# A change to a kernel

A Trainium2 kernel in raw Bass. Each change is traced through the code before it is run; then its result is given, and at the end why.

## The inputs

From the reference program:

~~~python
kernel_name = 'mk_gnn_preln_d4_gnn_r64_8ecb8f'
~~~

The reference program's inputs, by name, type and shape:

~~~text
x: float32 [100000, 96]
src: int32 [25000]
dst: int32 [25000]
edge_attr_17: float32 [25000, 17]
edge_attr_4: float32 [25000, 4]
edge_attr_96: float32 [25000, 96]
L1_gnn_W1: float32 [96, 17]
L1_gnn_b1: float32 [96]
L1_gnn_W2: float32 [96, 96]
L1_gnn_b2: float32 [96]
L1_gnn_Ws: float32 [96, 96]
L1_gnn_bs: float32 [96]
L1_gnn_Wn: float32 [96, 96]
L1_gnn_bn: float32 [96]
L2_gnn_W_node: float32 [96, 96]
L2_gnn_b_node: float32 [96]
L2_gnn_g_node: float32 [96]
L2_gnn_beta_node: float32 [96]
L2_gnn_W_edge: float32 [4, 96]
L2_gnn_b_edge: float32 [96]
L2_gnn_g_edge: float32 [96]
L2_gnn_beta_edge: float32 [96]
L2_gnn_W_msg: float32 [288, 96]
L2_gnn_b_msg: float32 [96]
L2_gnn_g_msg: float32 [96]
L2_gnn_beta_msg: float32 [96]
L3_gnn_Wq: float32 [96, 96]
L3_gnn_bq: float32 [96]
L3_gnn_Wk: float32 [96, 96]
L3_gnn_bk: float32 [96]
L3_gnn_We: float32 [96, 96]
L3_gnn_be: float32 [96]
L3_gnn_Wv: float32 [96, 96]
L3_gnn_bv: float32 [96]
~~~

## The kernel

This version passes the check below. Parts that the changes do not touch are left out, as marked.

~~~python
from contextlib import ExitStack
import concourse.bass as bass
from concourse import mybir
F32 = mybir.dt.float32
F16 = mybir.dt.float16
I32 = mybir.dt.int32
ALU = mybir.AluOpType
ACT = mybir.ActivationFunctionType
D = 96
EP = 125
GT = 4
GE = GT * EP
# ... lines 13 to 32 left out
    before = me.n if me else 0
# ... lines 34 to 64 left out
        before = me.n if me else 0
# ... lines 66 to 88 left out
def build(nc, A, out):
    N = A["x"].shape[0]
    E = A["src"].shape[0]
# ... lines 92 to 107 left out
    x1 = internal("x1_table", N + GE)
# ... lines 109 to 113 left out
    with ctx:
# ... lines 115 to 130 left out
        def two(name):
            return [sem(f"{name}_even"), sem(f"{name}_odd")]
# ... lines 133 to 171 left out
        x1_ready, agg1_ready, zeros_ready = kept_sem("x1_ready"), kept_sem("agg1_ready"), kept_sem("zeros_ready")
        pool_gate, sp_gate = kept_sem("pool_gate"), kept_sem("sp_gate")
        def seen(pool):
            pool.sem_inc(pool_gate, 1)
        def sp_seen(sp):
            sp.sem_inc(sp_gate, 1)
# ... lines 178 to 208 left out
                act.wait_ge(self.var_ready, n)
                act.activation(self.w[0:P, 5, 0:G], self.w[0:P, 4, 0:G], ACT.Sqrt,
                               bias=eps_col[0:P, :], scale=1.0 / D).then_inc(self.root_ready, 1)
            def invert(self, v, me, n, P, G, rstd=None):
                v.wait_ge(self.root_ready, n)
                me.done(v.reciprocal(self.rstd[0:P, 0:G] if rstd is None else rstd, self.w[0:P, 5, 0:G]))
                me.settle()
        def half_count(at):
            return (R // 2) * at.turn + at.slot // 2 + 1
        def is_item(at, items):
            return not at.fixed or 0 <= at.n < items
        def one_group(groups, g):
            return groups[:, bass.ds(g, 1), :, :].rearrange("p g u k -> p (g u) k")
        def edge_row(src, g):
            return src.rearrange("(a n) -> a n", a=1)[:, bass.ds(g * GE, GE)].to_broadcast([EP, GE])
        keep_groups = keep_rows.rearrange("(g u p) k -> p g u k", u=GT, p=EP)
        e4_groups = A["edge_attr_4"].rearrange("(g u p) k -> p g u k", u=GT, p=EP)
        def per_tile(col, g, shape):
            return col[:, bass.ds(GT * g, GT)].rearrange("p (u a) -> p u a", a=1).to_broadcast(shape)
        def same_target(v, S, ROW, g):
            return v.tensor_tensor(S[:, :, :], ROW[:, :].rearrange("p (u e) -> p u e", u=GT), per_tile(dst_f, g, [EP, GT, EP]), ALU.is_equal)
        def by_tile(p, width=D):
            return p[0:EP, 0:GT * width].rearrange("p (u d) -> p u d", u=GT)
        with ExitStack() as c:
            LC = 4
            LH = HI // LC
            AHEAD0 = 24
            tri = lambda a: a * (a + 1) // 2 * EP
            TRI = tri(GT)
            dnext_row = sb("dnext_row", [TC, 2, EP], I32, c)
            dst_row_i = sb("dst_row_i", [TC, 2, EP], I32, c)
            src_row_i = sb("src_row_i", [TC, 2, EP], I32, c)
            rows_f = sb("rows_f", [TC, 3, 2, EP], c=c)
            key_i = sb("key_i", [TC, 2, 2, EP], I32, c)
            key_h = sb("key_h", [TC, 2, 2, EP], F16, c)
            first_i = sb("first_i", [TC, ET], I32, c)
            first_f = sb("first_f", [TC, ET], c=c)
            dnext_f = sb("dnext_f", [EP, ET], c=c)
            last_f = sb("last_f", [EP, ET], c=c)
            bits_i = sb("bits_i", [EP, 6, ET], I32, c)
            lo_f = sb("lo_f", [EP, ET], c=c)
            hi_f = sb("hi_f", [EP, ET], c=c)
            h_f = sb("h_f", [EP, 2, ET], c=c)
            iota_i = sb("iota_i", [EP, IW], I32, c)
            iota_h = sb("iota_h", [EP, IW], F16, c)
            chunk_i = sb("chunk_i", [NP, LC], I32, c)
            chunk_f = sb("chunk_f", [NP, LC], c=c)
            hot_hi = sb("hot_hi", [EP, 2, HI], F16, c)
            hot_lo = sb("hot_lo", [EP, 2, NP], F16, c)
            zero_h = sb("zero_h", [1, NP + HB], F16, c)
            deg_i = sb("deg_i", [NP, 2, HI], I32, c)
            deg_h = sb("deg_h", [NP, 2, LC, LH], F16, c)
            X = sb("l0_x", [EP, ET, D], c=c)
            KEY = [sb(f"l0_key{k}", [NP, 2, GE], F16, c) for k in range(2)]
            HOT = [sb(f"l0_hot{k}", [NP, 2, LC, GE], F16, c) for k in range(2)]
            found = sb("l0_found", [EP, 2, GT, LH], c=c)
            deg = sb("l0_deg", [EP, 2, GT], c=c)
            cap = [sb(f"l0_cap{k}", [EP, 2, GT], c=c) for k in range(2)]
            sq = [sb(f"l0_sq{k}", [EP, 3, GT], c=c) for k in range(2)]
            inv = [sb(f"l0_inv{k}", [EP, 3, GT], c=c) for k in range(2)]
            mean = [sb(f"l0_mean{k}", [EP, GT], c=c) for k in range(2)]
            st = sb("l0_st", [EP, GT, 6], c=c)
            w = sb("l0_w", [EP, 5, GT], c=c)
            fac = [sb(f"l0_fac{k}", [EP, 3, GT], c=c) for k in range(2)]
            MSG = [sb(f"l0_msg{k}", [EP, GT, D], c=c) for k in range(2)]
            TOT = [sb(f"l0_tot{k}", [EP, GT, D], c=c) for k in range(R)]
            S = [sb(f"l0_same{k}", [EP, TRI], c=c) for k in range(2)]
            ROW = [sb(f"l0_row{k}", [EP, GE], I32, c) for k in range(2)]
            earlier = sb("l0_earlier", [EP, GT, GE], F16, c)
            scrap = sb("l0_scrap", [EP, TRI], F16, c)
            to = [sb(f"l0_to{k}", [EP, GT], I32, c) for k in range(R)]
            spare_i = sb("l0_spare_i", [EP, GT], I32, c)
            spare = sb("l0_spare", [EP, GT], c=c)
            dup = sb("l0_dup", [EP, GT], c=c)
            off = sb("l0_off", [EP, 2, GT], c=c)
            e4 = [sb(f"e4_{k}", [EP, GT, 5], c=c) for k in range(R)]
            e4T = sb("e4T", [5, GE], c=c)
            efs = sb("efs", [D, GE], c=c)
            plook = pb("l0_plook", [NP, GT, 512], c)
            ptot = [pb(f"l0_ptot{k}", [EP, 512], c) for k in range(2)]
            pe4 = pb("pe4", [5, 512], c)
            pef = pb("pef", [D, 512], c)
            s_rows, s_w, s_first, s_keys = sem("rows_loaded"), sem("weights_loaded"), sem("firsts_loaded"), sem("keys_stored")
            s_fill, s_vs, s_const, s_sel, s_join = sem("fills_done"), sem("l0_steps"), sem("consts_ready"), sem("selects_ready"), sem("joins_compared")
            s_cols, s_turned, s_ints, s_keyed = sem("rows_as_floats"), sem("rows_turned"), sem("indices_ready"), sem("keys_ready")
            s_hot, s_deg, s_table = sem("hot_ready"), sem("degrees_added"), sem("degree_table_ready")
            s_key, s_row, s_e4, s_gat = two("l0_key_loaded"), two("l0_row_loaded"), ring_sems("e4_loaded"), ring_sems("l0_gathered")
            s_a, s_look, s_deg2, s_root = sem("l0_hots_ready"), sem("l0_looked_up"), sem("l0_var_ready"), sem("l0_root_ready")
            s_same, s_fac, s_msg, s_sum = sem("l0_same_ready"), sem("l0_factors_ready"), sem("l0_messages_ready"), sem("l0_summed")
            s_tot, s_to, s_sent = sem("l0_totals_ready"), sem("l0_targets_ready"), sem("l0_added")
            s_e4t, s_e4c, s_ef, s_efr, s_efs = sem("e4_turned"), sem("e4_copied"), sem("ef_made"), sem("ef_relu"), sem("ef_counted")
            row = lambda n: A[n].rearrange("(a n) -> a n", a=1)
            turned = lambda n: A[n].rearrange("o i -> i o")
            loads = [
                (Wedge[0:4, :], A["L2_gnn_W_edge"]), (Wedge[4:5, :], row("L2_gnn_b_edge")),
                (W1T[0:17, :], turned("L1_gnn_W1")), (W1T[17:18, :], row("L1_gnn_b1")),
                (W2T[0:D, :], turned("L1_gnn_W2")), (W2T[D:D + 1, :], row("L1_gnn_b2")),
                (WsT[0:D, :], turned("L1_gnn_Ws")), (WsT[D:D + 1, :], row("L1_gnn_bs")),
                (WnT[:, :], turned("L1_gnn_Wn")), (bn_row[D:D + 1, :], row("L1_gnn_bn")),
                (Wnode[0:D, :], A["L2_gnn_W_node"]), (Wnode[D:D + 1, :], row("L2_gnn_b_node")),
                (Wmsg[:, :, :], A["L2_gnn_W_msg"].rearrange("(k i) o -> i k o", k=3)),
                (WkV[0:D, 0:D], A["L3_gnn_Wk"]), (WkV[0:D, D:2 * D], A["L3_gnn_Wv"]),
                (WkV[D:D + 1, 0:D], row("L3_gnn_bk")), (WkV[D:D + 1, D:2 * D], row("L3_gnn_bv")),
                (Wq[0:D, :], A["L3_gnn_Wq"]), (Wq[D:D + 1, :], row("L3_gnn_bq")),
                (We[0:D, :], A["L3_gnn_We"]), (We[D:D + 1, :], row("L3_gnn_be")),
            ] + [(cols[:, k:k + 1], A[n].rearrange("(p a) -> p a", a=1)) for k, n in enumerate(
                ("L2_gnn_b_node", "L2_gnn_g_node", "L2_gnn_beta_node", "L2_gnn_g_edge",
                 "L2_gnn_beta_edge", "L2_gnn_b_msg", "L2_gnn_g_msg", "L2_gnn_beta_msg"))]
            NWE, NW = 16 * 2, 16 * len(loads)
            NROWS = 16 * 4
            half = TC * EP
            PIECES = 16
            piece = N // PIECES
            def tiles_of(n):
                return A[n].rearrange("(h t e) -> t h e", h=2, e=EP)
            def key_group(g):
                return key_table.rearrange("w (a n) -> a w n", a=1)[:, :, bass.ds(g * GE, GE)].to_broadcast([NP, 2, GE])
            with nc.Block() as block:
                @block.sync
                def _(sp):
                    with nc.allow_non_contiguous_dma(reason="small weights, and the first target of every tile, once"):
                        sp.dma_start(src_row_i[:, :, :], tiles_of("src")).then_inc(s_rows, 16)
                        sp.dma_start(dst_row_i[:, :, :], tiles_of("dst")).then_inc(s_rows, 16)
                        sp.wait_ge(s_fill, 1)
                        sp.dma_start(dnext_row[:, 0, :], A["dst"][1:1 + half].rearrange("(t e) -> t e", e=EP)).then_inc(s_rows, 16)
# ... lines 334 to 340 stand in the diff
                        sp.wait_ge(s_keyed, 1)
                        sp.dma_start(key_table.rearrange("w (h t e) -> t w h e", h=2, e=EP)[:, 0], key_h[:, 0, :, :]).then_inc(s_keys, 16)
                        sp.dma_start(key_table.rearrange("w (h t e) -> t w h e", h=2, e=EP)[:, 1], key_h[:, 1, :, :]).then_inc(s_keys, 16)
                        sp.wait_ge(s_keys, 32)
                        def step(at):
                            if is_item(at, GR):
                                free(sp, s_a, at, 2)
                                sp_seen(sp)
                                sp.dma_start(KEY[at.pair()][:, :, :], key_group(at.n)).then_inc(s_key[at.pair()], 16)
                                free(sp, s_same, at, 2)
                                sp_seen(sp)
                                sp.dma_start(ROW[at.pair()][:, :], edge_row(A["src"], at.n)).then_inc(s_row[at.pair()], 16)
                                free(sp, s_e4t, at, R)
                                sp_seen(sp)
                                sp.dma_start(e4[at.slot][:, :, 0:4], one_group(e4_groups, at.n)).then_inc(s_e4[at.slot], 16)
                        pipeline(sp, GR, 0, step)
                        firsts = A["dst"].rearrange("(t e) -> e t", e=EP)[0:1, :]
                        sp.dma_start(first_i[:, :], firsts.to_broadcast([TC, ET])).then_inc(s_first, 16)
                        for o, i in loads[2:]:
                            sp.dma_start(o, i).then_inc(s_w, 16)
                        sp.wait_ge(s_first, 32)
                        sp.wait_ge(s_w, NW)
                @block.gpsimd
                def _(pool):
                    pool.memset(dnext_row[:, :, :], -1).then_inc(s_fill, 1)
                    pool.memset(ident[:, :], 0.0).then_inc(s_fill, 1)
                    pool.memset(tile_sel[:, :, :], 0.0).then_inc(s_fill, 1)
                    pool.memset(earlier[:, :, :], 1.0).then_inc(s_fill, 1)
                    for k in range(R):
                        pool.memset(e4[k][:, :, :], 1.0).then_inc(s_fill, 1)
                    pool.wait_ge(s_fill, 2)
                    pool.affine_select(out=ident[:, :], in_=ident[:, :], compare_op=ALU.not_equal, fill=1.0,
                                       base=0, pattern=[[-1, 128]], channel_multiplier=1).then_inc(s_const, 1)
                    pool.memset(zero_h[:, :], 0.0).then_inc(s_const, 1)
                    pool.iota(iota_i[:, :], pattern=[[1, IW]], base=0, channel_multiplier=0).then_inc(s_const, 1)
                    pool.iota(chunk_i[:, :], pattern=[[NP, LC]], base=0, channel_multiplier=1).then_inc(s_const, 1)
                    pool.iota(spare_i[:, :], pattern=[[EP, GT]], base=N, channel_multiplier=1).then_inc(s_const, 1)
                    pool.memset(eps_col[:, :], LN_EPS).then_inc(s_const, 1)
                    pool.memset(zeros[:, :], 0.0).then_inc(zeros_ready, 1)
                    pool.memset(ones[:, :], 1.0).then_inc(s_const, 1)
                    pool.memset(src_i[:, ET:ET + AHEAD * GT], 0).then_inc(s_const, 1)
                    pool.memset(dst_i[:, ET:ET + AHEAD * GT], 0).then_inc(s_const, 1)
                    pool.memset(end_i[:, ET:ET + AHEAD * GT], 0).then_inc(s_const, 1)
                    pool.wait_ge(s_fill, 4 + R)
                    pool.affine_select(out=earlier[:, :, :], in_=earlier[:, :, :], compare_op=ALU.is_gt, fill=0.0,
                                       base=0, pattern=[[EP, GT], [-1, GE]], channel_multiplier=1).then_inc(s_const, 1)
                    pool.affine_select(out=tile_sel[:, :, :], in_=tile_sel[:, :, :], compare_op=ALU.not_equal, fill=1.0,
                                       base=0, pattern=[[TC, 2], [-1, ET]], channel_multiplier=1).then_inc(s_const, 1)
                    pool.wait_ge(s_ints, 1)
                    seen(pool)
                    def gather(t):
                        g, u = divmod(t, GT)
                        if u == 0 and g >= R:
                            pool.wait_ge(s_gat[g % R], 16 * GT * (g // R))
                            seen(pool)
                        pool.indirect_dma_start(X[:, t, :], None, A["x"], bass.IndirectOffsetOnAxis(ap=dst_i[:, t:t + 1], axis=0)).then_inc(s_gat[g % R], 16)
                    def add(g):
                        pool.wait_ge(s_tot, g + 1)
                        seen(pool)
                        pool.wait_ge(s_to, g + 1)
                        seen(pool)
                        if g:
                            pool.wait_ge(s_sent, 16 * GT * g)
                        else:
                            pool.wait_ge(x1_ready, 16 * (PIECES + 1))
                        seen(pool)
                        for u in range(GT):
                            pool.indirect_dma_start(x1, bass.IndirectOffsetOnAxis(ap=to[g % R][:, u:u + 1], axis=0), TOT[g % R][:, u, :], None,
                                                    compute_op=ALU.add).then_inc(s_sent, 16)
                    begun = AHEAD0 * GT
                    for t in range(begun):
                        gather(t)
                    for g in range(GR):
                        add(g)
                        upto = max(AHEAD0 * GT + -(-(GR - AHEAD0) * GT * (g + 1) // GR), GT * (g + 5))
                        for t in range(begun, min(ET, upto)):
                            gather(t)
                        begun = max(begun, min(ET, upto))
                    pool.wait_ge(s_join, 2)
                    pool.affine_select(out=joins[:, :, :], in_=joins[:, :, :], compare_op=ALU.is_gt, fill=0.0,
                                       base=0, pattern=[[-TC, 2], [1, ET]], channel_multiplier=-1).then_inc(s_sel, 1)
                    pool.wait_ge(s_sent, 16 * GT * GR)
                @block.scalar
# ... lines 424 to 431 stand in the diff
                    def clear(b, n):
                        act.dma_start(full[:, bass.ds(b, n), :], zeros[:, :].rearrange("p (a n) -> p a n", a=1).to_broadcast([NP, n, NG * D])).then_inc(agg1_ready, 16)
                    def step(at):
                        oo = at.back(2)
                        if is_item(oo, GR):
                            ready(act, s_sum, oo)
                            if not (oo.fixed and oo.n < R):
                                act.wait_ge(s_sent, 16 * GT * (oo.n - R + 1))
                            act.activation(TOT[oo.slot][:, :, :], by_tile(ptot[oo.pair()]), ACT.Copy).then_inc(s_tot, 1)
                        o = at.back(1)
                        if is_item(o, GR):
                            k = o.pair()
                            ready(act, s_e4t, o)
                            free(act, s_ef, o, 1)
                            act.activation(e4T[:, :], pe4[:, 0:GE], ACT.Copy).then_inc(s_e4c, 1)
                            ready(act, s_deg2, o)
                            act.activation(inv[k][:, :, :], sq[k][:, :, :], ACT.Sqrt).then_inc(s_root, 1)
                        if is_item(oo, GR):
                            ready(act, s_ef, oo)
                            free(act, s_efs, oo, 1)
                            act.activation(efs[:, :], pef[:, 0:GE], ACT.Relu).then_inc(s_efr, 1)
                        if is_item(o, GR):
                            k = o.pair()
                            ready(act, s_fac, o)
                            free(act, s_sum, o, 2)
                            for u in range(GT):
                                x = X[:, bass.ds(GT * o.n + u, 1), :].rearrange("p a d -> p (a d)")
                                last = act.activation(MSG[k][:, u, :], x, ACT.Relu, bias=fac[k][:, 2, u:u + 1], scale=fac[k][:, 1, u:u + 1])
                            last.then_inc(s_msg, 1)
                        if is_item(at, GR) and not (at.fixed and 2 * at.n >= FULL):
                            clear(2 * at.n, min(2, FULL - 2 * at.n) if at.fixed else 2)
                    pipeline(act, GR, 2, step)
                @block.tensor
                def _(pe):
                    pe.wait_ge(s_const, 2)
                    for h in range(2):
                        pe.matmul(plook[:, h, 0:HB], zero_h[0:1, 0:NP], zero_h[0:1, NP:NP + HB], start=True, stop=False)
                    pe.wait_ge(s_cols, 3)
                    for n in range(3):
                        for h in range(2):
                            last = pe.transpose(plook[0:EP, 2 + n // 2, (n % 2) * ET + h * TC:(n % 2) * ET + (h + 1) * TC],
                                                rows_f[:, n, h, :], ident[0:TC, 0:TC])
                    last.then_inc(s_turned, 1)
                    def degrees(t):
                        for k in range(2):
                            pe.wait_ge(s_hot, 2 * t + k + 1)
                            for h in range(2):
                                last = pe.matmul(plook[:, h, 0:HB], hot_lo[:, k, :], hot_hi[:, k, h * HB:(h + 1) * HB],
                                                 start=False, stop=False, skip_group_check=True)
                            last.then_inc(s_deg, 1)
                    loop(pe, ET // 2, degrees)
                    for h in range(2):
                        last = pe.matmul(plook[:, h, 0:HB], zero_h[0:1, 0:NP], zero_h[0:1, NP:NP + HB], start=False, stop=True)
                    last.then_inc(s_deg, 1)
                    pe.wait_ge(s_table, 1)
                    pe.wait_ge(s_w, NWE)
                    pe.wait_ge(s_const, 12)
                    def step(at):
                        if is_item(at, GR):
                            H = HOT[at.pair()]
                            ready(pe, s_a, at)
                            free(pe, s_deg2, at, 1)
                            for u in range(GT):
                                for k in range(2):
                                    for j in range(LC):
                                        for s in range(2):
                                            last = pe.matmul(plook[0:EP, u, k * LH:(k + 1) * LH], H[:, k, j, u * EP:(u + 1) * EP], deg_h[:, s, j, :],
                                                             start=(j == 0 and s == 0), stop=(j == LC - 1 and s == 1))
                            last.then_inc(s_look, 1)
                        o = at.back(1)
                        if is_item(o, GR):
                            k = o.pair()
                            ready(pe, s_msg, o)
                            ready(pe, s_same, o)
                            free(pe, s_tot, o, 2)
                            for i in range(GT):
                                for j in range(i, GT):
                                    last = pe.matmul(ptot[k][:, i * D:(i + 1) * D], S[k][:, tri(j) + i * EP:tri(j) + (i + 1) * EP], MSG[k][:, j, :],
                                                     start=(j == i), stop=(j == GT - 1))
                            last.then_inc(s_sum, 1)
# ... lines 512 to 725 left out
        def send(pool, table, rows, idx, s_ready, s_put, top):
            def step(at):
                if is_item(at, GR):
                    ready(pool, s_ready, at)
                    seen(pool)
# ... lines 731 to 738 left out
        with ExitStack() as c:
# ... lines 740 to 760 left out
            ea_groups = A["edge_attr_17"].rearrange("(g u p) k -> p g u k", u=GT, p=EP)
            with nc.Block() as block:
                @block.sync
                def _(sp):
                    sp.wait_ge(s_one, R + 2)
                    def step(at):
                        if is_item(at, GR):
                            free(sp, s_same, at, R)
                            sp_seen(sp)
                            sp.dma_start(ROW[at.slot][:, :], edge_row(A["dst"], at.n)).then_inc(s_row[at.slot], 16)
                            free(sp, s_at, at, R)
                            sp_seen(sp)
# ... lines 773 to 775 left out
                def _(pool):
                    def step(at):
                        if is_item(at, GR):
                            ready(pool, s_staged, at)
                            seen(pool)
                            if not (at.fixed and at.n < R):
                                free(pool, s_c, at, R)
                                seen(pool)
                            for u in range(GT):
                                pool.indirect_dma_start(X[at.slot][:, u, :], None, x1, bass.IndirectOffsetOnAxis(ap=idx[at.slot][:, u:u + 1], axis=0)).then_inc(s_gat[at.slot], 16)
# ... lines 786 to 922 left out
        with ExitStack() as c:
# ... lines 924 to 962 left out
            with nc.Block() as block:
                @block.sync
                def _(sp):
                    def step(at):
                        if is_item(at, NB):
                            P, G = shape(at)
                            free(sp, s_x2, at, R)
                            sp_seen(sp)
                            sp.dma_start(X[at.slot][0:P, 0:G, :].rearrange("p g f -> p (g f)"), one_block(x1, at)).then_inc(s_x[at.slot], 16)
                            free(sp, s_z, at, R)
                            sp_seen(sp)
                            sp.dma_start(AG[at.slot][0:P, 0:G, :].rearrange("p g f -> p (g f)"), one_block(agg1, at)).then_inc(s_a[at.slot], 16)
                        o = at.back(R)
                        if is_item(o, NB):
                            P, G = shape(o)
                            ready(sp, s_x2, o)
                            sp_seen(sp)
# ... lines 980 to 984 left out
                def _(pool):
                    def normalise(at, T, a, src, C, s_d, s_c, s_turned):
                        P, G = shape(at)
                        k = at.pair()
                        if not (at.fixed and at.n < 2):
                            free(pool, s_turned, at, 2)
                            seen(pool)
                        pool.tensor_tensor(C[k][0:P, 0:G, :], src[at.slot][0:P, 0:G, :], over_row(T.mean, P, a, G), ALU.subtract).then_inc(s_d, 1)
                        ready(pool, s_d, at)
                        seen(pool)
                        pool.tensor_tensor(C[k][0:P, 0:G, :], C[k][0:P, 0:G, :], over_row(T.rstd, P, a, G), ALU.mult).then_inc(s_c, 1)
                    def step(at):
                        ready(pool, s_m, at)
                        seen(pool)
# ... lines 999 to 1171 left out
        with ExitStack() as c:
# ... lines 1173 to 1185 left out
            with nc.Block() as block:
                @block.sync
                def _(sp):
                    def step(at):
                        if is_item(at, NB):
                            P, G = shape(at)
                            free(sp, s_xc, at, R)
                            sp_seen(sp)
# ... lines 1194 to 1196 left out
                def _(pool):
                    def step(at):
                        if is_item(at, NB):
                            P, G = shape(at)
                            landed(pool, s_x, at)
                            seen(pool)
                            if not (at.fixed and at.n < 2):
                                free(pool, s_c, at, 2)
                                seen(pool)
                            pool.tensor_tensor(CN[at.pair()][0:P, 0:G, :], X[at.slot][0:P, 0:G, :], kept(mean_n, at, P, G), ALU.subtract).then_inc(s_cn, 1)
                            if not (at.fixed and at.n < R):
                                free(pool, s_o, at, R)
                                seen(pool)
# ... lines 1210 to 1279 left out
        def gather_both(pool, X, table, idx, s_staged, s_done, s_gat):
            def step(at):
                if is_item(at, GR):
                    ready(pool, s_staged, at)
                    seen(pool)
                    if not (at.fixed and at.n < R):
                        free(pool, s_done, at, R)
                        seen(pool)
# ... lines 1288 to 1292 left out
        def load_kept(sp, KP, s_used, s_kp):
            def step(at):
                if is_item(at, GR):
                    free(sp, s_used, at, R)
                    sp_seen(sp)
# ... lines 1298 to 1301 left out
        with ExitStack() as c:
# ... lines 1303 to 1326 left out
            with nc.Block() as block:
                @block.sync
                def _(sp):
                    sp.wait_ge(s_one, R + 3)
                    def step(at):
                        if is_item(at, GR):
                            free(sp, s_same, at, R)
                            sp_seen(sp)
                            sp.dma_start(ROW[at.slot][:, :], edge_row(A["dst"], at.n)).then_inc(s_row[at.slot], 16)
                            free(sp, s_et, at, R)
                            sp_seen(sp)
                            sp.dma_start(E4[at.slot][:, :, 0:4], one_group(e4_groups, at.n)).then_inc(s_e4[at.slot], 16)
                        o = at.back(R)
                        if is_item(o, GR):
                            ready(sp, s_b, o)
                            sp_seen(sp)
# ... lines 1343 to 1532 left out
        with ExitStack() as c:
# ... lines 1534 to 1552 left out
            ea_groups = A["edge_attr_96"].rearrange("(g u p) k -> p g u k", u=GT, p=EP)
            with nc.Block() as block:
                @block.sync
                def _(sp):
                    def step(at):
                        if is_item(at, GR):
                            free(sp, s_same, at, R)
                            sp_seen(sp)
                            sp.dma_start(ROW[at.slot][:, :], edge_row(A["dst"], at.n)).then_inc(s_row[at.slot], 16)
                            free(sp, s_at, at, R)
                            sp_seen(sp)
                            sp.dma_start(EA[at.slot][:, :, :], one_group(ea_groups, at.n)).then_inc(s_ea[at.slot], 16)
                        o = at.back(2)
                        if is_item(o, GR):
                            landed(sp, s_gat, o, 32 * GT)
                            sp_seen(sp)
                            sp.dma_start(one_group(keep_groups, o.n), X[o.slot][:, GT:2 * GT, :]).then_inc(s_keep[o.slot], 16)
                        o = at.back(3)
                        if is_item(o, GR):
                            landed(sp, s_keep, o)
                            sp_seen(sp)
                            ready(sp, s_c, o)
                            sp_seen(sp)
# ... lines 1576 to 1762 left out
~~~

## The check

Each version is built for the chip and then run in the instruction-level simulator with its race detector on. The run must end, and the outputs must be finite and agree with the reference within bounds. A version can fail by a data race, a semaphore race, a deadlock, NaN or inf, wrong values, a read of memory that it has not written, or a refusal by the build. The simulator fills memory that was never written with NaN and refuses most reads of bytes that still belong to an earlier tile.

## Change 1, to the kernel above

~~~diff
--- before.py
+++ after.py
@@ -334,7 +334,10 @@
                         sp.dma_start(dnext_row[0:TC - 1, 1, :], A["dst"][1 + half:1 + E - EP].rearrange("(t e) -> t e", e=EP)).then_inc(s_rows, 16)
                         sp.dma_start(dnext_row[TC - 1:TC, 1, 0:EP - 1], A["dst"][E - EP + 1:E].rearrange("(a e) -> a e", a=1)).then_inc(s_first, 16)
                         sp.wait_ge(s_rows, NROWS)
-                        for k in range(0, PIECES, 2):
+                        for k in range(PIECES):
+                            if k > 1:
+                                sp.wait_ge(x1_ready, 16 * (k - 1))
+                                sp_seen(sp)
                             sp.dma_start(x1[piece * k:piece * (k + 1), :], A["x"][piece * k:piece * (k + 1), :]).then_inc(x1_ready, 16)
                         for o, i in loads[0:2]:
                             sp.dma_start(o, i).then_inc(s_w, 16)
@@ -424,8 +427,6 @@
                 def _(act):
                     act.wait_ge(s_rows, NROWS)
                     act.wait_ge(zeros_ready, 1)
-                    for k in range(1, PIECES, 2):
-                        act.dma_start(x1[piece * k:piece * (k + 1), :], A["x"][piece * k:piece * (k + 1), :]).then_inc(x1_ready, 16)
                     act.dma_start(x1[N:N + GE, :].rearrange("(p a) b -> p (a b)", p=EP), zeros[0:EP, 0:GT * D]).then_inc(x1_ready, 16)
                     full = agg1[0:FULL * BLK, :].rearrange("(b p g) f -> p b (g f)", p=NP, g=NG)
                     act.dma_start(agg1[FULL * BLK:N, :].rearrange("(p g) f -> p (g f)", g=TAILG), zeros[0:TAILP, 0:TAILG * D]).then_inc(agg1_ready, 16)
~~~

### Trace

1. The diff, hunk by hunk.
 - Hunk 1, `sync`: the x1 copy loop goes from `range(0, PIECES, 2)` to `range(PIECES)`. For k > 1 it gains `sp.wait_ge(x1_ready, 16 * (k - 1))` and `sp_seen(sp)`. It touches DRAM `x1`, DRAM `A["x"]`, `x1_ready` and `sp_gate`.
 - Hunk 2, `scalar`: the loop over odd k is removed. The zero fill `x1[N:N + GE, :]`, with its `.then_inc(x1_ready, 16)`, stays on the scalar queue.

2. Coverage of `x1`. Before, SP copied k = 0, 2, ..., 14 and ACT copied 1, 3, ..., 15. Now SP copies 0, 1, 2, ..., 15. Piece k covers rows `piece * k` to `piece * (k + 1)`: k = 0 gives 0 to piece, k = 7 gives 7·piece to 8·piece, and k = 15 ends at 16·piece. The same sixteen ranges are each written once. The zero fill begins at row N and does not meet them. Source and destination are both DRAM with equal shapes, and SP already issued this form, so the operands are legal.

3. Total of `x1_ready`. Sixteen pieces give 256 and the zero fill gives 16, so 272. Pool's consumer in `add(0)` is `pool.wait_ge(x1_ready, 16 * (PIECES + 1))` = 272. That needs every increment, so the first scatter-add into `x1` follows all copies and the fill. Is there a data race on `x1`? In the printed lines, none: this wait closes it.

4. Can SP hang in the new waits? Before k = 2, SP has issued pieces 0 and 1, which supply 32 for a wait of 16. Before k = 8, eight pieces supply 128 for a wait of 112. Before k = 15, fifteen supply 240 for a wait of 224. Each wait can be met from SP's own earlier DMAs even when ACT contributes nothing. ACT needs `s_rows` at `NROWS` = 64, whose DMAs precede this loop on SP, and `zeros_ready`, which Pool raises after waits on its own `s_fill` only. No cycle appears.

5. `sp_seen(sp)` adds 14 increments of `sp_gate`. Could they satisfy some wait early? No printed line waits on `sp_gate`, and many other SP waits are already followed by `sp_seen`. Nothing printed is disturbed.

6. Which increments can meet the new waits? Take k = 2. In flight on `x1_ready` are piece 0 (+16), piece 1 (+16) and ACT's zero fill (+16). ACT issues the fill after `act.wait_ge(s_rows, NROWS)` and `act.wait_ge(zeros_ready, 1)`. Neither orders it against SP's loop, since SP passes its own `sp.wait_ge(s_rows, NROWS)` at the same point. The possible total is 48 and the wait asks for 16. Piece 0 alone, piece 1 alone, the fill alone, or a mixture of partial engine increments can meet it.

7. Does queue order settle that? The Trainium skill's DMA page says completion is not FIFO per issuing engine, and that when DMAs in flight share a semaphore, a later one's engine increments can fill the count before an earlier one has landed. Pieces 0 and 1 on one queue are therefore not distinguished by 16. Even if the SP queue completed in order, the fill is issued from ACT and could stand in for a piece.

8. A middle trip and the last. At k = 8, pieces 0 to 7 and the fill can supply up to 144 against a wait of 112. At k = 15, the possible sum is 256 against 224. All fourteen waits are below the sum of increments that may be outstanding, so none names a fixed set.

9. Does the ambiguity harm data? SP issues another disjoint copy after each wait and reads nothing the wait was meant to protect. Values stay right because of the 272 wait. The fault is in the semaphore use itself, which the race detector examines apart from the data.

10. Comparison with the other partial counts. `s_keys` is waited at 32 after exactly two DMAs. `s_sent` is waited at `16 * GT * g`, and Pool issues group g only after that wait, so the count names all earlier adds. `KEY` and `ROW` loads use even and odd semaphores, and `e4` loads use ring semaphores. PE's wait of `NWE` = 32 on `s_w` covers `loads[0:2]`; `loads[2:]` comes after SP's pipeline, whose frees depend on PE's progress. The new waits have no such ordering.

11. Removed block: ACT's two waits remain and still guard the reads of `zeros`. Nothing else was tied to the odd copies.

12. Weighing: coverage, totals and liveness close; no data race or wrong value follows. What remains is a throttle wait met by different increments from two queues, present at k = 2 on every schedule. The forecast is a semaphore race reported at the first `sp.wait_ge(x1_ready, 16)`. The remaining doubt is whether the detector reports a wait that protects no data.

Verdict before the run: it fails with a semaphore race (chance of passing: 7 in 100).

### Result

The version failed with a semaphore race.

~~~text
SemaphoreRace: SP (I-62) waits for semaphore $100 x1_ready >= 16, which can be met by SP (I-59) (incremented it to 16) and also by Activation (I-1948) (incremented it to 48): on hardware the wait may pass after either.
~~~

## Trying a fix

Step 6 found it: x1_ready >= 16 on SP can be met by SP (I-59), which raised it to 16, or by Activation (I-1948), the zero fill, which raised it to 48. Each throttle wait must name every increment issued so far, the fill included; all fourteen come from one line.

~~~diff
--- before.py
+++ after.py
@@ -336,6 +336,6 @@
                         sp.wait_ge(s_rows, NROWS)
                         for k in range(PIECES):
-                            if k > 1:
-                                sp.wait_ge(x1_ready, 16 * (k - 1))
+                            if k > 1 and k % 2 == 0:
+                                sp.wait_ge(x1_ready, 16 * (k + 1))
                                 sp_seen(sp)
                             sp.dma_start(x1[piece * k:piece * (k + 1), :], A["x"][piece * k:piece * (k + 1), :]).then_inc(x1_ready, 16)
~~~

Before even k, pieces 0 to k - 1 and the fill supply exactly 16 * (k + 1): 48 at k = 2, 240 at k = 14. Later pieces are issued after the wait, so each set is fixed and at most two copies are outstanding. The total stays 272. SP now depends on ACT's fill, but that needs only 64 on s_rows and Pool's early zeros_ready, so no cycle shows. Left-out lines and a hidden second fault are the remaining risk. Chance of passing: 91 in 100.

The patched version passed the check.

The run confirms that no race remains in the simulator; the patched version was not run on a chip. The patch cures the fault but adds more order than needed: each pair of copies waits for the whole previous pair, and `k = 2` also for ACT's fill, so the rolling overlap is given up. "Each throttle wait must name every increment" holds only on one shared semaphore; one for even pieces, one for odd and a third for the fill, with Pool's wait split to match, would keep the overlap.

## Why change 1 failed

A wait for a count is sound when the increments that can meet it form one fixed set, or when any left uncounted are ordered after the wait or after the counted ones. The checker's message applies this rule, and it agrees with the Trainium skill's DMA page. Before the change, the printed lines waited on `x1_ready` only for its full total, which names every increment whatever the order between the two queues.

On a chip the wait may pass early, but it only paces disjoint copies. `add(0)` still needed all 272, so the printed code shows no harm to data.

The trace in hindsight. Steps 6 and 7 decided it, and step 12 placed the fault at the right wait. The counts of step 8 also hold. Step 11 is loose: of ACT's two waits only `act.wait_ge(zeros_ready, 1)` guards the reads of `zeros`, while the one on `s_rows` counts SP's index loads; the forecast does not rest on it. The doubt left in step 12, whether a wait that protects no data is reported, is settled: it is. Step 10 leaned on `free` and `ring_sems`, whose bodies are left out; its listed counts bear no part in this failure. The trace named no second fault, and the patched version showed none. Step 4's finding that ACT and Pool form no cycle with SP gained weight there, since SP now does wait for the fill, and the run ended.

To carry over. When a change adds a wait for less than a semaphore's full total, list every DMA that may be in flight on it, from every queue. Check that the count names one fixed set, and that every increment left uncounted is ordered after the wait or after the counted ones. On one semaphore, a wait for everything issued on every queue passes this check if all later increments are ordered after the wait, at the price of draining it. Rolling pacing that keeps two unordered DMAs in flight needs a semaphore for each slot, with no other queue's DMA on it that is left uncounted and is ordered neither after the wait nor after the counted ones.
